# Transformer block: decayed squared-score attention with shared and routed expert layers

A Trainium2 kernel in raw Bass, and a series of changes to it. Each change is traced through the code, then its result is given.

Each engine runs its own instruction stream, and hand-written semaphore waits order the streams; `Passed` drops a wait whose count has already been seen. Steps below `T0` are setup. After that, 640 steps cover 32 pairs of batch and head, with 20 steps to a pair: the tensor queue issues `scores(n)` into PSUM banks 0 and 1, the scalar engine squares them into a ring of seven `A` buffers, and `values` follows four steps later into banks 2 and 3. Projections, transposes and expert matmuls are side jobs that rotate through PSUM banks 4 to 7, and `bank_of` makes each one wait until the bank's previous job has been read out. The SBUF tensor `U` is carved more than once, so attention buffers lie over setup buffers that have to be finished with first.

## The inputs

The reference program's inputs, by name, type and shape:

~~~text
L0_attn_x: float32 [4, 1024, 128]
L0_attn_w_attn: float32 [128, 2056]
L0_attn_w_proj: float32 [1024, 128]
L0_attn_ln_w: float32 [64]
L0_ffn_ln_g: float32 [128]
L0_ffn_ln_b: float32 [128]
L0_ffn_Wr: float32 [128, 7]
L0_ffn_W1: float32 [7, 128, 512]
L0_ffn_W3: float32 [7, 128, 512]
L0_ffn_W2: float32 [7, 512, 128]
L0_ffn_W1s: float32 [128, 512]
L0_ffn_W3s: float32 [128, 512]
L0_ffn_W2s: float32 [512, 128]
~~~

## The kernel

This version passes the check below. Parts that the changes do not touch are left out, as marked.

~~~python
import math
from contextlib import ExitStack
import numpy as np
import concourse.bass as bass
from concourse import mybir
from concourse.alu_op_type import AluOpType as ALU
B, T, C = 4, 1024, 128
NB = 8
NBLK = B * NB
KVH = 8
HD = 64
NE = 7
CAP = 366
SLOT = 384
FF = 512
LAG = 4
GUARD = 1e-15
CLAMP = 60.0
C_ID, C_UT, C_US, C_ONE, C_H, C_IM8, C_I384, C_COS, C_SIN = 0, 128, 256, 384, 512, 576, 584, 592, 1104
NCONST = 1616
NS, NA, NYG = 2, 7, 4
T0 = 232
NSTEP = 640
LASTT = T0 + NSTEP + 60
UNIT_END = (1, 5, 11, 19)
UNIT_START = (0, 2, 6, 12)
ES_AT = (0, 0, 64, 192)
MAXOPS = (0, 1, 4, 9)
FIRST_EXPERT, FIRST_COMBINE = 10, 340
FIRST = {154: ("proj", 0, 0), 158: ("proj", 0, 1), 162: ("proj", 0, 2), 165: ("q", 0, 0), 166: ("proj", 0, 3),
# ... lines 31 to 33 left out
    def __init__(self, engine):
        self.engine, self.at = engine, {}
    def wait_ge(self, sem, value):
        if self.at.get(sem.name, 0) < value:
            self.engine.wait_ge(sem, value)
            self.at[sem.name] = value
def step_of(n):
    p, r = divmod(n, 20)
    m = 0 if r < 2 else 1 if r < 6 else 2 if r < 12 else 3
    return p, m, r - UNIT_START[m]
def due(t, offset, first=0, last=31):
    p, r = divmod(t - T0 - offset, 20)
    return p if r == 0 and first <= p <= last else None
def side_jobs(t):
    if t < T0:
        return [FIRST[t]] if t in FIRST else []
    jobs = []
    for m, at in enumerate((5, 9, 15, 23)):
        if (p := due(t, at)) is not None:
            jobs.append(("max", p, m))
    for half, at in enumerate((47, 48)):
        if (p := due(t, at)) is not None:
            jobs.append(("fin", p, half))
    for half, at in enumerate((51, 52)):
        if (p := due(t, at)) is not None and p % 2 == 1:
            jobs.append(("wp", p // 2, half))
    for m, at in ((2, 0), (3, 2), (0, -14), (1, -8)):
        if (p := due(t, at, 0 if m > 1 else 1)) is not None:
            jobs.append(("q", p, m))
    for half, at in enumerate((-16, -14)):
        if (p := due(t, at, 2)) is not None and p % 2 == 0:
            jobs.append(("k", p // 2, half))
    for blk, at in enumerate((-38, -36, -34, -32, -30, -28, -20, -18)):
        if (p := due(t, at, 2)) is not None and p % 2 == 0:
            jobs.append(("proj", p // 2, blk))
    if (p := due(t, 1, FIRST_EXPERT, FIRST_EXPERT + NE - 1)) is not None:
        jobs.append(("xe", p - FIRST_EXPERT))
    for n in range(8):
        if (p := due(t, 4 + n, FIRST_EXPERT, FIRST_EXPERT + NE - 1)) is not None:
            jobs.append(("up", p - FIRST_EXPERT, n))
    for q in range(3):
        if (p := due(t, 14 + q, FIRST_EXPERT, FIRST_EXPERT + NE - 1)) is not None:
            jobs.append(("down", p - FIRST_EXPERT, q))
    return jobs
def ring_banks():
    bank, before, last, at = {}, {}, {}, 0
    for t in range(LASTT):
        ring = (6, 7) if t < T0 else (4, 5, 6, 7)
        for job in side_jobs(t):
            if job[0] == "down" and job[2] > 0:
                bank[job] = bank["down", job[1], 0]
                continue
            bank[job] = ring[at % len(ring)]
            at += 1
            before[job] = last.get(bank[job])
            last[bank[job]] = job
    return bank, before
def block_program(nc, x, w_qkv, w_gate, wvT, w_proj, ln_w2, ln_g, ln_b, wr, w1, w3, w2, w1s, w3s, w2s, const,
                  out):
    f32, f32r, u32, i32 = mybir.dt.float32, mybir.dt.float32r, mybir.dt.uint32, mybir.dt.int32
    ACT = mybir.ActivationFunctionType
    AX = mybir.AxisListType.X
    v, s, te, g, sy = nc.vector, nc.scalar, nc.tensor, nc.gpsimd, nc.sync
    xe_d = nc.dram_tensor("xe_d", (NE * SLOT, C), f32, kind="Internal").ap()
    ye_d = nc.dram_tensor("ye_d", (NE * SLOT, C), f32, kind="Internal").ap()
    k_d = nc.dram_tensor("k_d", (2, 64, T), f32, kind="Internal").ap()
    H_d = nc.dram_tensor("H_d", (B * KVH * NB, 128), f32, kind="Internal").ap()
    ctx = ExitStack()
    with ctx:
        def sb(name, cols, dt=f32):
            return ctx.enter_context(nc.sbuf_tensor(name, [128, cols], dt))
        def sem(name):
            return ctx.enter_context(nc.semaphore(name))
        def sems(names):
            return [sem(n) for n in names.split()]
        def bc(ap, axis, n):
            shape = list(ap.shape)
            shape.insert(axis, n)
            return ap.unsqueeze(axis).broadcast_to(shape)
        K_ = sb("consts", NCONST)
# ... lines 114 to 119 left out
        GB = sb("GB", 2)
        WR = sb("WR", 16)
        negG = sb("negG", 256)
        ES, EB = sb("ES", 384), sb("EB", 384)
        gk = sb("gk", 64)
        idx_s, idx_g = sb("idx_s", 64, u32), sb("idx_g", 64, u32)
        SM = sb("SM", 1024)
        YG = sb("YG", NYG * 128)
# ... lines 128 to 130 left out
        NU = 25472
        U = sb("U", NU)
        def carve(first):
            at = [first]
            def take(n):
                a = at[0]
                at[0] += n
                assert at[0] <= NU, at
                return U[:, a:a + n]
            return take
        take = carve(0)
        QK = [take(3072) for _ in range(2)]
        RAW0, ROT = take(384), take(384)
        Vt = [take(1024) for _ in range(2)]
        A = [take(512) for _ in range(NA)]
        RUN = [take(512) for _ in range(3)]
        D = [take(384) for _ in range(3)]
        take(512)
        Y = [take(1024) for _ in range(2)]
        YT = [take(1024) for _ in range(2)]
        HR = take(1024)
        EXPERTS = 20864
        take = carve(EXPERTS)
        EW = [take(512) for _ in range(3)]
        XE, XET, YE = take(384), take(384), take(384)
        GTe = take(1536)
        take = carve(0)
        W32 = take(2048)
        HL = take(64)
        take = carve(3072)
        RW_ = take(2048)
        wpr = take(1024)
        take = carve(6912)
        XC = [take(1024) for _ in range(2)]
        hT = take(4096)
        W1S, W3S, W2S = take(512), take(512), take(512)
        GT = [take(2048) for _ in range(2)]
        SIL = [take(512) for _ in range(2)]
        Z0 = GT[1][:, 0:896]
        take = carve(EXPERTS)
        hn = take(4096)
        wv_ = take(512)
        P = [ctx.enter_context(nc.psum_tensor(f"P{i}", [128, 512], f32)) for i in range(8)]
        s_c, s_w, s_hd, s_z, s_sc, s_ye, s_out, s_wp, s_ws, s_ew, s_xe, s_hr, s_k1 = sems(
            "s_c s_w s_hd s_z s_sc s_ye s_out s_wp s_ws s_ew s_xe s_hr s_k1")
        s_x = [sem(f"s_x{i}") for i in range(4)]
        s_kd = [sem(f"s_kd{i}") for i in range(2)]
        s_k0 = [sem(f"s_k0{i}") for i in range(2)]
        s_yg = [sem(f"s_yg{i}") for i in range(NYG)]
        p_xt, p_gate, p_ht, p_rt, p_ca, p_cb, p_sd, p_wv, p_wpe, p_cs, p_hc, p_tt, p_cn = sems(
            "p_xt p_gate p_ht p_rt p_ca p_cb p_sd p_wv p_wpe p_cs p_hc p_tt p_cn")
        p_s, p_av, p_q, p_k, p_proj, p_max, p_fin, p_wp, p_xe, p_up, p_dn = sems(
            "p_s p_av p_q p_k p_proj p_max p_fin p_wp p_xe p_up p_dn")
        a_wg, a_xth, a_ht, a_silu, a_wv, a_wh, a_wp, a_ex, a_hs, a_es, a_e1 = sems(
            "a_wg a_xth a_ht a_silu a_wv a_wh a_wp a_ex a_hs a_es a_e1")
        a_sq, a_qh, a_kh, a_raw, a_v, a_d, a_y, a_ysq, a_yt, a_xet, a_esilu, a_ye = sems(
            "a_sq a_qh a_kh a_raw a_v a_d a_y a_ysq a_yt a_xet a_esilu a_ye")
        v_z, v_wgl, v_st, v_ag, v_rs, v_xc, v_hn, v_xtl, v_gt, v_add, v_wl, v_hl, v_one = sems(
            "v_z v_wgl v_st v_ag v_rs v_xc v_hn v_xtl v_gt v_add v_wl v_hl v_one")
        v_ch, v_lg, v_na, v_z1, v_pre, v_lG, v_hc, v_ng, v_esd, v_es = sems(
            "v_ch v_lg v_na v_z1 v_pre v_lG v_hc v_ng v_esd v_es")
        v_ro, v_oh, v_tot, v_cnt, v_is, v_ig, v_e1, v_gk = sems("v_ro v_oh v_tot v_cnt v_is v_ig v_e1 v_gk")
        v_d, v_mx, v_ql, v_kl, v_cos, v_mred, v_f, v_wp, v_cmb, v_eg, v_cp = sems(
            "v_d v_mx v_ql v_kl v_cos v_mred v_f v_wp v_cmb v_eg v_cp")
        g_hn, g_sin, g_rot, g_sel, g_n1, g_n2 = sems("g_hn g_sin g_rot g_sel g_n1 g_n2")
        BANK, BEFORE = ring_banks()
        def read_out(job):
            kind, i = job[0], job[1]
            if kind == "proj":
                return v_cos, 8 * i + job[2] + 1
            if kind == "q":
                return v_ql, 4 * i + job[2] + 1
            if kind == "k":
                return v_kl, 2 * i + job[2] + 1
            if kind == "max":
                return v_mred, 4 * i + job[2] + 1
            if kind == "fin":
                return a_yt, 2 * i + job[2] + 1
            if kind == "wp":
                return v_wp, 2 * i + job[2] + 1
            if kind == "xe":
                return a_xet, i + 1
            if kind == "up":
                n = job[2]
                return (a_esilu, 4 * i + n + 1) if n < 4 else (v_eg, 4 * i + n - 3)
            return a_ye, i + 1
        x_v = x.rearrange("b (k p) c -> b p k c", p=128)
        out_v = out.rearrange("b (k p) c -> b p k c", p=128)
        acc_v = acc[:, :].rearrange("p (b k c) -> p b k c", b=B, k=NB)
# ... lines 220 to 222 left out
        RW = RW_.rearrange("p (a n) -> p a n", a=4)
# ... lines 224 to 228 left out
        RAW = [RAW0, K_[:, C_UT:C_ONE + 128]]
        M_ = [SM[:, 16 * i:16 * i + 16] for i in range(2)]
        sdn, srr, svv, shf, stm, sgg = ([SM[:, 64 + 32 * n + 16 * i:80 + 32 * n + 16 * i] for i in range(2)]
                                        for n in range(6))
        def norm_small(b):
            sm = SM[:, 64 * b:64 * b + 64]
            return sm[:, 8:24].rearrange("p (k a) -> p k a", a=2), [sm[:, 24 + 8 * i:32 + 8 * i] for i in range(4)]
        block = ctx.enter_context(nc.Block())
        @block.sync
        def _(eng):
# ... lines 239 to 265 left out
            def load_decay_row(p):
                r = (p // 8 * KVH + p % 8) * NB
                sp.wait_ge(s_hd, 32)
                if p:
                    sp.wait_ge(a_d, 4 * p)
                sy.dma_start(HR, H_d[r:r + NB, :].rearrange("k t -> (k t)").partition_broadcast(128)).then_inc(s_hr, 16)
            load_decay_row(0)
            def load_expert(e, up):
                if up:
                    sp.wait_ge(s_sc, 16 * 64)
                    sp.wait_ge(p_wpe, 2)
                    sp.wait_ge(p_up, 8 * e)
                    sy.dma_start(EW[0], w1[e]).then_inc(s_ew, 16)
                    sy.dma_start(EW[1], w3[e]).then_inc(s_ew, 16)
                    sp.wait_ge(p_xe, e)
                    sy.dma_start(XE.rearrange("p (a c) -> p a c", c=128), xe_v[e]).then_inc(s_xe, 16)
                else:
# ... lines 283 to 285 left out
            def store_out(b):
                for half in range(2):
                    sy.dma_start(out_v[b, :, 4 * half:4 * half + 4], acc_v[:, b, 4 * half:4 * half + 4]).then_inc(s_out, 16)
# ... lines 289 to 333 left out
        def _(eng):
            pe = Passed(eng)
            def bank_of(job):
                last = BEFORE[job]
                if last is not None:
                    pe.wait_ge(*read_out(last))
                elif BANK[job] == 4:
                    pe.wait_ge(v_add, 8)
                elif BANK[job] == 5:
                    pe.wait_ge(v_cnt, 1)
                elif BANK[job] == 6:
                    pe.wait_ge(a_wp, 1)
                else:
                    pe.wait_ge(a_wp, 2)
                return P[BANK[job]]
            def setup(t):
# ... lines 350 to 399 left out
                for gi in range(8):
                    for half in range(2):
                        if t == min(68 + 24 * gi + 6 * half, 231):
# ... lines 403 to 409 left out
                            if half == 1:
                                mm.then_inc(p_sd, 1)
                if t == 135:
                    pe.wait_ge(s_wp, 96)
                    for hh in range(2):
# ... lines 415 to 419 left out
                        for u in range(4):
                            mm = te.matmul(P[6 + hh][:, 64 * u:64 * u + 64], wv_[half, 128 * u:128 * u + 128],
                                           K_[half, C_H:C_H + 64], start=True, stop=True)
                        mm.then_inc(p_wv, 1)
                for i in range(2):
                    if t == 149 + i:
# ... lines 426 to 429 left out
                        for hh in range(2):
                            mm = te.matmul(P[6 + i][64 * hh:64 * hh + 64, :], HLm[half, :], wp_v[half, hh],
                                           start=True, stop=True)
                        mm.then_inc(p_wpe, 1)
                if t == 151:
                    pe.wait_ge(v_z1, 1)
                    pe.wait_ge(v_lg, 1)
                    te.matmul(P[5][:, 0:256], utri, RW[:, 3, 0:256], start=True, stop=True)
                    te.matmul(P[5][:, 256:512], ones, RW[:, 3, 0:256], start=True, stop=True).then_inc(p_cs, 1)
                if t == 166:
                    pe.wait_ge(v_hc, 1)
                    for i in range(2):
                        tr = te.transpose(P[5][:, 128 * i:128 * i + 128], Hc[:, 128 * i:128 * i + 128], ident)
                    tr.then_inc(p_hc, 1)
                if t == 184:
                    pe.wait_ge(v_oh, 1)
                    pe.wait_ge(a_hs, 1)
                    te.matmul(P[5][:, :], ones, RW_[:, 1536:2048], start=True, stop=True).then_inc(p_tt, 1)
                if t == 186:
                    pe.wait_ge(v_tot, 1)
                    te.matmul(P[5][:, :], ustr, RW_[:, 1536:2048], start=True, stop=True).then_inc(p_cn, 1)
            def side(job):
                kind = job[0]
                if kind == "proj":
# ... lines 454 to 457 left out
                    for n, (xt, w) in enumerate(((XTh, Wh), (XTh, Wl), (XTl, Wh))):
                        mm = te.matmul(pb[:, :], xt[:, o:o + 128], w[:, 512 * hu:512 * hu + 512], start=n == 0, stop=n == 2)
                    mm.then_inc(p_proj, 1)
                elif kind == "q":
                    p, m = job[1:]
# ... lines 463 to 466 left out
                    for kb in range(2):
                        tr = te.transpose(pb[:, 128 * kb:128 * kb + 128], qk[:, 2 * m + kb, 128 * hu:128 * hu + 128], ident)
                    tr.then_inc(p_q, 1)
                elif kind == "k":
                    u, half = job[1:]
                    qk = QK[u % 2].rearrange("p (k n) -> p k n", k=NB)
                    pb = bank_of(job)
                    pe.wait_ge(g_rot, 8 * u + 4 * half + 4)
                    for q in range(4):
                        tr = te.transpose(pb[:, 128 * q:128 * q + 128], qk[:, 4 * half + q, 256:384], ident)
                    tr.then_inc(p_k, 1)
                elif kind == "max":
                    p, m = job[1:]
                    pb = bank_of(job)
                    pe.wait_ge(v_mx, 16 * p + MAXOPS[m] + max(2 * m + 1, 1))
                    for q in range(4):
                        tr = te.transpose(pb[:, 128 * q:128 * q + 128], RUN[(4 * p + m) % 3][:, 128 * q:128 * q + 128], ident)
                    tr.then_inc(p_max, 1)
                elif kind == "fin":
                    p, half = job[1:]
                    pb = bank_of(job)
                    pe.wait_ge(g_n2, p + 1)
                    for q in range(4):
                        o = 512 * half + 128 * q
                        tr = te.transpose(pb[:, 128 * q:128 * q + 128], Y[p % 2][:, o:o + 128], ident)
                    tr.then_inc(p_fin, 1)
                elif kind == "wp":
                    u, half = job[1:]
                    h = 2 * u % 8
                    pb = bank_of(job)
                    pe.wait_ge(a_yt, 4 * u + 4)
                    for q in range(4):
                        o = 512 * half + 128 * q
                        for pp in range(2):
                            mm = te.matmul(pb[:, 128 * q:128 * q + 128], YT[pp][:, o:o + 128],
                                           Wp[:, 128 * (h + pp):128 * (h + pp) + 128], start=pp == 0, stop=pp == 1)
                    mm.then_inc(p_wp, 1)
                elif kind == "xe":
                    e = job[1]
                    pb = bank_of(job)
                    pe.wait_ge(s_xe, 16 * (e + 1))
                    for q in range(3):
                        tr = te.transpose(pb[:, 128 * q:128 * q + 128], XE[:, 128 * q:128 * q + 128], ident)
                    tr.then_inc(p_xe, 1)
                elif kind == "up":
                    e, n = job[1:]
                    w, f = n // 4, n % 4
                    pb = bank_of(job)
                    pe.wait_ge(a_xet, e + 1)
                    pe.wait_ge(s_ew, 48 * (e + 1))
                    te.matmul(pb[:, 0:384], EW[w][:, 128 * f:128 * f + 128], XET, start=True, stop=True).then_inc(p_up, 1)
                else:
                    e, q = job[1:]
# ... lines 520 to 524 left out
                    if q == 2:
                        mm.then_inc(p_dn, 1)
            def scores(n):
                p, m, j = step_of(n)
# ... lines 529 to 532 left out
                if last:
                    rq = rq.rearrange("p (a t) -> p a t", a=2)[:, :, 128:256]
                pe.wait_ge(a_qh, un + 1)
                pe.wait_ge(v_ql, un + 1)
                if ki == 0:
# ... lines 538 to 542 left out
                    pe.wait_ge(a_silu, 32)
                    pe.wait_ge(v_gt, 32)
                else:
                    pe.wait_ge(a_sq, n - NS + 1)
                te.matmul(P[si][:, 0:cols], Kh[ki][:, 128 * j:128 * j + 128], rq, start=True, stop=False)
                te.matmul(P[si][:, 0:cols], Kl[ki][:, 128 * j:128 * j + 128], rq, start=False, stop=True).then_inc(p_s, 1)
            def values(n):
                p, m, j = step_of(n)
                un, u, hu = 4 * p + m, p // 2, p % 2
                last = j == 2 * m + 1
                a_ = A[n % NA]
                vt = Vt[u % 2].rearrange("p (k n d) -> p k n d", k=NB, d=64)[:, j, hu]
                ob = P[2 + un // 2 % 2]
                if j == 0 and m % 2 == 0:
                    if un < 4:
                        pe.wait_ge(a_silu, 32)
                        pe.wait_ge(v_gt, 32)
                    else:
                        pe.wait_ge(a_y, un // 2 - 1)
                pe.wait_ge(a_v, 8 * u + j + 1)
                if j >= 2 * m:
                    pe.wait_ge(v_d, 2 * un + j - 2 * m + 1)
                else:
                    pe.wait_ge(a_sq, n + 1)
                for kb in range(1 if last else 0, 2):
                    for hd in range(2):
                        at = 128 * hd if last else 256 * hd + 128 * kb
                        o = 256 * (m % 2) + 128 * kb + 64 * hd
                        mm = te.matmul(ob[:, o:o + 64], a_[:, at:at + 128], vt, start=j == kb == hd == 0,
                                       stop=last and hd == 1)
                mm.then_inc(p_av, 1)
            for t in range(LASTT):
                n = t - T0
                if t < T0:
                    setup(t)
                for job in side_jobs(t):
                    side(job)
                if 0 <= n < NSTEP:
                    scores(n)
                if 0 <= n - LAG < NSTEP:
                    values(n - LAG)
        @block.scalar
        def _(eng):
            ac = Passed(eng)
            ac.wait_ge(s_w, 64)
            s.activation(Wgh[:, :], WR[:, 8:16], ACT.Copy).then_inc(a_wg, 1)
            def setup(t):
                for b in range(B):
                    for i in range(2):
                        o = 1024 * b + 512 * i
                        if t == 24 + 28 * b + 4 * i:
                            ac.wait_ge(p_xt, 2 * b + i + 1)
                            s.activation(XTh[:, o:o + 512], P[6][:, :], ACT.Copy).then_inc(a_xth, 1)
                        if t == 38 + 28 * b + 4 * i:
                            ac.wait_ge(p_ht, 2 * b + i + 1)
# ... lines 598 to 604 left out
                if t == 135:
                    for hh in range(2):
                        ac.wait_ge(p_wv, hh + 1)
                        s.activation(W4[:, :, 384 + 64 * hh:448 + 64 * hh],
                                     P[6 + hh][:, 0:256].rearrange("p (u n) -> p u n", u=4), ACT.Copy).then_inc(a_wv, 1)
                if t == 136:
                    ac.wait_ge(v_na, 1)
                    s.activation(RW[:, 1, 0:256], RW[:, 3, 256:512], ACT.Exp).then_inc(a_ex, 1)
                if t in (137, 139, 141, 143):
                    o = 256 * (t - 137)
                    ac.wait_ge(a_wv, 2)
                    s.activation(Wh[:, o:o + 512], W32[:, o:o + 512], ACT.Copy).then_inc(a_wh, 1)
                if t in (149, 150):
                    i = t - 149
                    ac.wait_ge(p_wpe, i + 1)
                    s.activation(Wp[:, 512 * i:512 * i + 512], P[6 + i][:, :], ACT.Copy).then_inc(a_wp, 1)
                if t == 167:
                    ac.wait_ge(p_hc, 1)
                    s.activation(Hs, P[5][:, 0:256], ACT.Copy).then_inc(a_hs, 1)
                if t == 171:
                    ac.wait_ge(v_esd, 1)
# ... lines 626 to 629 left out
            def decays(p, m):
                un = 4 * p + m
                b, h = p // 8, p % 8
                ac.wait_ge(s_hr, 16 * (p + 1))
                ac.wait_ge(v_ng, 1)
                if un < 3:
                    ac.wait_ge(p_sd, 8)
                    ac.wait_ge(p_cb, 32)
                    ac.wait_ge(p_rt, 4)
                else:
                    ac.wait_ge(v_d, 2 * (un - 3) + 2)
                for k2 in range(2):
                    n = NB * KVH * b + KVH * (2 * m + k2) + h
                    lo, hi = (0, 256) if k2 == 0 else (256, 384)
                    ex = s.activation(D[un % 3][:, lo:hi], HR[:, 256 * m + 128 * k2:256 * m + 256], ACT.Exp,
                                      bias=negG[:, n:n + 1])
                ex.then_inc(a_d, 1)
            def side(job):
                kind = job[0]
                if kind == "proj":
                    u, blk = job[1:]
                    idx, pb = 8 * u + blk, P[BANK[job]]
                    vt = Vt[u % 2].rearrange("p (k n d) -> p k n d", k=NB, d=64)[:, blk]
                    ac.wait_ge(p_proj, idx + 1)
                    ac.wait_ge(g_sin, idx if idx <= 8 else idx - 1)
                    if u == 1:
                        ac.wait_ge(p_cn, 1)
                    s.activation(RAW[blk % 2 if u > 0 else 0], pb[:, 0:384], ACT.Copy).then_inc(a_raw, 1)
                    ac.wait_ge(v_one, 2)
                    if u > 1:
                        ac.wait_ge(p_av, 40 * (u - 1))
                    s.activation(vt[:, :, 0:63], pb[:, 384:512].rearrange("p (n d) -> p n d", d=64)[:, :, 0:63],
                                 ACT.Copy).then_inc(a_v, 1)
                elif kind == "q":
                    p, m = job[1:]
                    un, pb = 4 * p + m, P[BANK[job]]
                    ac.wait_ge(p_q, un + 1)
                    if un >= 3:
                        last = un - 3
                        ac.wait_ge(p_s, 20 * (last // 4) + UNIT_END[last % 4] + 1)
                    for hd in range(2):
                        cp = s.activation(Qt[un % 3][0:64, 256 * hd:256 * hd + 256], pb[64 * hd:64 * hd + 64, 0:256], ACT.Copy)
                    cp.then_inc(a_qh, 1)
                elif kind == "k":
                    u, half = job[1:]
                    ac.wait_ge(p_k, 2 * u + half + 1)
                    if u:
                        ac.wait_ge(p_s, 20 * (2 * u - 1))
                    s.activation(Kh[0][:, 512 * half:512 * half + 512], P[BANK[job]][:, :], ACT.Copy).then_inc(a_kh, 1)
                elif kind == "fin":
                    p, half = job[1:]
                    ac.wait_ge(p_fin, 2 * p + half + 1)
                    ac.wait_ge(v_f, 15 * p + 3)
                    s.activation(YT[p % 2][:, 512 * half:512 * half + 512], P[BANK[job]][:, :], ACT.Copy).then_inc(a_yt, 1)
                elif kind == "xe":
                    e = job[1]
                    ac.wait_ge(p_xe, e + 1)
                    ac.wait_ge(p_up, 8 * e)
                    s.activation(XET, P[BANK[job]][:, 0:384], ACT.Identity, scale=GB[:, 0:1],
                                 bias=GB[:, 1:2]).then_inc(a_xet, 1)
                elif kind == "up" and job[2] < 4:
                    e, f = job[1:]
                    ac.wait_ge(p_up, 8 * e + f + 1)
                    ac.wait_ge(p_dn, e)
                    s.activation(GTe[:, 384 * f:384 * f + 384], P[BANK[job]][:, 0:384], ACT.Silu).then_inc(a_esilu, 1)
                elif kind == "down" and job[2] == 2:
                    e = job[1]
                    ac.wait_ge(p_dn, e + 1)
                    ac.wait_ge(s_ye, 16 * e)
                    s.activation(YE, P[BANK[job]][:, 0:384], ACT.Copy).then_inc(a_ye, 1)
            def square(n):
                p, m, j = step_of(n)
                b, h = p // 8, p % 8
                cols = 256 if j == 2 * m + 1 else 512
                a_, ps = A[n % NA], P[n % NS]
                ac.wait_ge(p_s, n + 1)
                if n >= NA:
                    q, m0, j0 = step_of(n - NA)
                    ac.wait_ge(v_mx, 16 * q + MAXOPS[m0] + max(j0, 1))
                if j < 2 * m:
                    c = ES_AT[m] + 16 * m * b + KVH * j + h
                    ac.wait_ge(v_es, 1)
                    s.activation(a_, ps[:, :], ACT.Square, scale=ES[:, c:c + 1], bias=EB[:, c:c + 1]).then_inc(a_sq, 1)
                else:
                    s.activation(a_[:, 0:cols], ps[:, 0:cols], ACT.Square, scale=0.125).then_inc(a_sq, 1)
            for t in range(LASTT):
                n = t - T0
                if t < T0:
                    setup(t)
                if t == T0:
                    decays(0, 0)
                    decays(0, 1)
                for i, at in enumerate((10, 24)):
                    if (p := due(t, at)) is not None:
                        ac.wait_ge(p_av, 20 * p + UNIT_END[2 * i + 1] + 1)
                        if p > 1:
                            ac.wait_ge(p_fin, 2 * (p - 2) + 2)
                        s.activation(Y[p % 2][:, 512 * i:512 * i + 512], P[2 + i][:, :], ACT.Copy).then_inc(a_y, 1)
                for job in side_jobs(t - 1):
                    side(job)
                if (p := due(t, 32)) is not None:
                    u = p // 2
                    ac.wait_ge(g_n1, p + 1)
                    ac.wait_ge(p_wp, 2 * u)
                    s.activation(YT[p % 2][:, 0:1008].rearrange("p (n d) -> p n d", d=63),
                                 Y[p % 2].rearrange("p (n d) -> p n d", d=64)[:, :, 0:63], ACT.Square).then_inc(a_ysq, 1)
                for m, at in ((2, 2), (3, 4), (0, -12), (1, -6)):
                    if (p := due(t, at, 0 if m > 1 else 1)) is not None:
                        decays(p, m)
                if 0 <= n < NSTEP:
                    square(n)
        @block.vector
        def _(eng):
# ... lines 743 to 801 left out
            def chain(op):
                nonlocal links
                op.then_inc(v_ch, 1)
                links += 1
# ... lines 806 to 887 left out
            def route():
# ... lines 889 to 891 left out
                OH = oh_flat.rearrange("p (a k e) -> p a k e", a=2, e=8)
# ... lines 893 to 1000 left out
            def setup(t):
# ... lines 1002 to 1018 left out
                for gi in range(8):
                    if t == min(80 + 24 * gi, 231):
                        o = 512 * gi
                        ve.wait_ge(p_sd, gi + 1)
                        v.tensor_tensor(acc[:, o:o + 512], P[4][:, :], acc[:, o:o + 512], ALU.add).then_inc(v_add, 1)
                if t in (138, 140, 142, 144):
                    o = 256 * (t - 138)
# ... lines 1026 to 1038 left out
            def side(job):
                kind = job[0]
                if kind == "max":
                    p, m = job[1:]
                    ve.wait_ge(p_max, 4 * p + m + 1)
                    v.tensor_reduce(M_[p % 2].rearrange("p (k a) -> p a k", a=2)[:, :, 2 * m:2 * m + 2],
                                    P[BANK[job]][:, :].rearrange("p (a k t) -> p a k t", a=2, k=2), AX,
                                    ALU.max).then_inc(v_mred, 1)
                elif kind == "wp":
                    u, half = job[1:]
                    o = 1024 * (u // 4) + 512 * half
                    ve.wait_ge(p_wp, 2 * u + half + 1)
                    ve.wait_ge(v_add, 8)
                    ve.wait_ge(v_wp, 2 * u + half)
                    ve.wait_ge(v_cmb, added)
                    v.tensor_tensor(acc[:, o:o + 512], P[BANK[job]][:, :], acc[:, o:o + 512], ALU.add).then_inc(v_wp, 1)
                elif kind == "up" and job[2] >= 4:
                    e, f = job[1], job[2] - 4
                    gt = GTe[:, 384 * f:384 * f + 384]
                    ve.wait_ge(p_up, 8 * e + f + 5)
                    ve.wait_ge(a_esilu, 4 * e + f + 1)
                    v.tensor_tensor(gt, gt, P[BANK[job]][:, 0:384], ALU.mult).then_inc(v_eg, 1)
            def side_after_act(job):
                kind = job[0]
                if kind == "proj":
                    u, blk = job[1:]
                    idx = 8 * u + blk
                    ve.wait_ge(a_v, idx + 1)
                    if u == 1:
                        ve.wait_ge(p_wpe, 2)
                        ve.wait_ge(s_hd, 32)
                    if u > 1:
                        ve.wait_ge(p_q, 8 * (u - 1))
                        ve.wait_ge(p_k, 2 * (u - 1))
                    v.tensor_tensor(QK[u % 2].rearrange("p (k n d) -> p k n d", k=NB, d=64)[:, blk],
                                    P[BANK[job]][:, 0:384].rearrange("p (n d) -> p n d", d=64), bc(cos[:, blk], 1, 6),
                                    ALU.mult).then_inc(v_cos, 1)
                elif kind == "q":
                    p, m = job[1:]
                    un, pb = 4 * p + m, P[BANK[job]]
                    ve.wait_ge(a_qh, un + 1)
                    for hd in range(2):
                        cols = slice(256 * hd, 256 * hd + 256)
# ... lines 1082 to 1084 left out
                elif kind == "k":
                    u, half = job[1:]
                    cols = slice(512 * half, 512 * half + 512)
                    ve.wait_ge(a_kh, 2 * u + half + 1)
                    v.tensor_tensor(Kl[0][:, cols], P[BANK[job]][:, :], Kh[0][:, cols].bitcast(f32),
                                    ALU.subtract).then_inc(v_kl, 1)
            def maxima(n):
# ... lines 1092 to 1096 left out
                at = 16 * p + MAXOPS[m]
                ve.wait_ge(a_sq, n + 1)
                if j >= 2 * m:
                    a3 = a_[:, 0:cols].rearrange("p (a t) -> p a t", a=2)
# ... lines 1101 to 1110 left out
                if j == 1:
                    a0 = A[(n - 1) % NA]
                    ve.wait_ge(p_max, un - 2)
                    if m == 0:
                        a03 = a0.rearrange("p (a t) -> p a t", a=2)
                        v.tensor_copy(r3[:, :, 0:128], a03[:, :, 0:128]).then_inc(v_cp, 1)
                        v.tensor_tensor(r3[:, :, 128:256], a03[:, :, 128:256],
                                        a_[:, 0:256].rearrange("p (a t) -> p a t", a=2), ALU.max).then_inc(v_mx, 1)
                    else:
                        v.tensor_tensor(run, a0, a_, ALU.max).then_inc(v_mx, 1)
                    return
                ve.wait_ge(v_mx, at + j - 1)
                if last:
                    v.tensor_tensor(r3[:, :, 128:256], r3[:, :, 128:256],
                                    a_[:, 0:256].rearrange("p (a t) -> p a t", a=2), ALU.max).then_inc(v_mx, 1)
                else:
                    v.tensor_tensor(run, run, a_, ALU.max).then_inc(v_mx, 1)
# ... lines 1128 to 1183 left out
            def normalise(b):
                mv, (_, _, _, rs) = norm_small(b)
                po.wait_ge(v_xc, b + 1)
                po.wait_ge(v_rs, 12 * (2 * b + 2))
                for k in range(NB):
                    o = 1024 * b + 128 * k
                    nm = g.tensor_scalar(hn[:, o:o + 128], XC[b % 2][:, 128 * k:128 * k + 128], mv[:, k, 0:1],
                                         rs[:, k:k + 1], ALU.subtract, ALU.mult)
                nm.then_inc(g_hn, 1)
# ... lines 1193 to 1276 left out
def kernel(**inputs):
# ... lines 1278 to 1303 left out
    args = [nc.dram_tensor(n, a.shape, mybir.dt.from_np(a.dtype), kind="ExternalInput").ap() for n, a in arrays.items()]
    out = nc.dram_tensor("out_0", (B, T, C), mybir.dt.float32, kind="ExternalOutput").ap()
# ... lines 1306 to 1309 left out
~~~

## The check

Each version is built for the chip and then run in the instruction-level simulator with its race detector on. The run must end, and the outputs must be finite and agree with the reference within bounds. A version can fail by a data race (a PSUM bank conflict among them), a semaphore race, a deadlock, NaN or inf, wrong values, a read of memory that it has not written, or a refusal by the build. The simulator fills memory that was never written with NaN and refuses most reads of bytes that still belong to an earlier tile.

## Change 1, to the kernel above

This one passes the check and is taken as given; a later change starts from it.

~~~diff
--- before.py
+++ after.py
@@ -179,12 +179,12 @@
         s_yg = [sem(f"s_yg{i}") for i in range(NYG)]
         p_xt, p_gate, p_ht, p_rt, p_ca, p_cb, p_sd, p_wv, p_wpe, p_cs, p_hc, p_tt, p_cn = sems(
             "p_xt p_gate p_ht p_rt p_ca p_cb p_sd p_wv p_wpe p_cs p_hc p_tt p_cn")
-        p_s, p_av, p_q, p_k, p_proj, p_max, p_fin, p_wp, p_xe, p_up, p_dn = sems(
-            "p_s p_av p_q p_k p_proj p_max p_fin p_wp p_xe p_up p_dn")
+        p_s, p_av, p_q, p_k, p_proj, p_max, p_y, p_fin, p_wp, p_xe, p_up, p_dn = sems(
+            "p_s p_av p_q p_k p_proj p_max p_y p_fin p_wp p_xe p_up p_dn")
         a_wg, a_xth, a_ht, a_silu, a_wv, a_wh, a_wp, a_ex, a_hs, a_es, a_e1 = sems(
             "a_wg a_xth a_ht a_silu a_wv a_wh a_wp a_ex a_hs a_es a_e1")
-        a_sq, a_qh, a_kh, a_raw, a_v, a_d, a_y, a_ysq, a_yt, a_xet, a_esilu, a_ye = sems(
-            "a_sq a_qh a_kh a_raw a_v a_d a_y a_ysq a_yt a_xet a_esilu a_ye")
+        a_sq, a_qh, a_kh, a_raw, a_v, a_d, a_nt, a_y, a_ysq, a_yt, a_xet, a_esilu, a_ye = sems(
+            "a_sq a_qh a_kh a_raw a_v a_d a_nt a_y a_ysq a_yt a_xet a_esilu a_ye")
         v_z, v_wgl, v_st, v_ag, v_rs, v_xc, v_hn, v_xtl, v_gt, v_add, v_wl, v_hl, v_one = sems(
             "v_z v_wgl v_st v_ag v_rs v_xc v_hn v_xtl v_gt v_add v_wl v_hl v_one")
         v_ch, v_lg, v_na, v_z1, v_pre, v_lG, v_hc, v_ng, v_esd, v_es = sems(
~~~

## Change 2, on top of change 1

~~~diff
--- before.py
+++ after.py
@@ -51,6 +51,9 @@
     for m, at in enumerate((5, 9, 15, 23)):
         if (p := due(t, at)) is not None:
             jobs.append(("max", p, m))
+    for i, at in enumerate((11, 25)):
+        if (p := due(t, at)) is not None:
+            jobs.append(("y", p, i))
     for half, at in enumerate((47, 48)):
         if (p := due(t, at)) is not None:
             jobs.append(("fin", p, half))
@@ -145,7 +148,7 @@
         A = [take(512) for _ in range(NA)]
         RUN = [take(512) for _ in range(3)]
         D = [take(384) for _ in range(3)]
-        take(512)
+        NT = take(512)
         Y = [take(1024) for _ in range(2)]
         YT = [take(1024) for _ in range(2)]
         HR = take(1024)
@@ -204,6 +207,8 @@
                 return v_kl, 2 * i + job[2] + 1
             if kind == "max":
                 return v_mred, 4 * i + job[2] + 1
+            if kind == "y":
+                return a_y, 2 * i + job[2] + 1
             if kind == "fin":
                 return a_yt, 2 * i + job[2] + 1
             if kind == "wp":
@@ -482,6 +487,13 @@
                     for q in range(4):
                         tr = te.transpose(pb[:, 128 * q:128 * q + 128], RUN[(4 * p + m) % 3][:, 128 * q:128 * q + 128], ident)
                     tr.then_inc(p_max, 1)
+                elif kind == "y":
+                    p, i = job[1:]
+                    pb = bank_of(job)
+                    pe.wait_ge(a_nt, 4 * p + 2 * i + 2)
+                    for q in range(4):
+                        tr = te.transpose(pb[:, 128 * q:128 * q + 128], NT[:, 128 * q:128 * q + 128], ident)
+                    tr.then_inc(p_y, 1)
                 elif kind == "fin":
                     p, half = job[1:]
                     pb = bank_of(job)
@@ -552,24 +564,24 @@
                 last = j == 2 * m + 1
                 a_ = A[n % NA]
                 vt = Vt[u % 2].rearrange("p (k n d) -> p k n d", k=NB, d=64)[:, j, hu]
-                ob = P[2 + un // 2 % 2]
-                if j == 0 and m % 2 == 0:
-                    if un < 4:
+                ob = P[2 + un % 2]
+                if j == 0:
+                    if un < 2:
                         pe.wait_ge(a_silu, 32)
                         pe.wait_ge(v_gt, 32)
                     else:
-                        pe.wait_ge(a_y, un // 2 - 1)
+                        pe.wait_ge(a_nt, un - 1)
                 pe.wait_ge(a_v, 8 * u + j + 1)
                 if j >= 2 * m:
                     pe.wait_ge(v_d, 2 * un + j - 2 * m + 1)
                 else:
                     pe.wait_ge(a_sq, n + 1)
-                for kb in range(1 if last else 0, 2):
-                    for hd in range(2):
-                        at = 128 * hd if last else 256 * hd + 128 * kb
-                        o = 256 * (m % 2) + 128 * kb + 64 * hd
-                        mm = te.matmul(ob[:, o:o + 64], a_[:, at:at + 128], vt, start=j == kb == hd == 0,
-                                       stop=last and hd == 1)
+                for hd in range(2):
+                    if last:
+                        o, r = ob[64 * hd:64 * hd + 64, 128:256], a_[:, 128 * hd:128 * hd + 128]
+                    else:
+                        o, r = ob[64 * hd:64 * hd + 64, 0:256], a_[:, 256 * hd:256 * hd + 256]
+                    mm = te.matmul(o, vt, r, start=j == 0, stop=last)
                 mm.then_inc(p_av, 1)
             for t in range(LASTT):
                 n = t - T0
@@ -676,6 +688,11 @@
                     if u:
                         ac.wait_ge(p_s, 20 * (2 * u - 1))
                     s.activation(Kh[0][:, 512 * half:512 * half + 512], P[BANK[job]][:, :], ACT.Copy).then_inc(a_kh, 1)
+                elif kind == "y":
+                    p, i = job[1:]
+                    ac.wait_ge(p_y, 2 * p + i + 1)
+                    ac.wait_ge(p_fin, 2 * (p - 2) + 2)
+                    s.activation(Y[p % 2][:, 512 * i:512 * i + 512], P[BANK[job]][:, :], ACT.Copy).then_inc(a_y, 1)
                 elif kind == "fin":
                     p, half = job[1:]
                     ac.wait_ge(p_fin, 2 * p + half + 1)
@@ -705,6 +722,7 @@
                 ac.wait_ge(p_s, n + 1)
                 if n >= NA:
                     q, m0, j0 = step_of(n - NA)
+                    ac.wait_ge(p_av, n - NA + 1)
                     ac.wait_ge(v_mx, 16 * q + MAXOPS[m0] + max(j0, 1))
                 if j < 2 * m:
                     c = ES_AT[m] + 16 * m * b + KVH * j + h
@@ -719,12 +737,13 @@
                 if t == T0:
                     decays(0, 0)
                     decays(0, 1)
-                for i, at in enumerate((10, 24)):
+                for m, at in enumerate((6, 10, 16, 24)):
                     if (p := due(t, at)) is not None:
-                        ac.wait_ge(p_av, 20 * p + UNIT_END[2 * i + 1] + 1)
-                        if p > 1:
-                            ac.wait_ge(p_fin, 2 * (p - 2) + 2)
-                        s.activation(Y[p % 2][:, 512 * i:512 * i + 512], P[2 + i][:, :], ACT.Copy).then_inc(a_y, 1)
+                        un = 4 * p + m
+                        ac.wait_ge(p_av, 20 * p + UNIT_END[m] + 1)
+                        ac.wait_ge(p_y, 2 * p + m // 2)
+                        s.activation(NT[:, 256 * (m % 2):256 * (m % 2) + 256], P[2 + un % 2][:, 0:256],
+                                     ACT.Copy).then_inc(a_nt, 1)
                 for job in side_jobs(t - 1):
                     side(job)
                 if (p := due(t, 32)) is not None:
~~~

The change makes `values` accumulate its product transposed, copies each unit into `NT`, and adds a "y" job that transposes `NT` back for `Y`. Two things are to be checked: whether the start flags in `values` keep both 64-partition halves of a bank accumulating correctly, and whether `a_nt`, `p_y` and `a_y` order every reuse of `NT`, of `P[2]` and `P[3]`, and of the ring bank.

Each `hd` writes `ob[64 * hd:64 * hd + 64, 0:256]` with `start=j == 0`. The Trainium skill, in "PSUM — Partial Sum Buffer", says that such a start clears the written bits of the whole bank, but only in the 32-partition quadrants written. The halves 0:64 and 64:128 share no quadrant, so neither start disturbs the other. Later blocks add, and the last block, with `j` at least 1, adds into columns 128:256 only. Both halves accumulate correctly.

A copy into `NT` waits for `p_y, 2 * p + m // 2`, the number of "y" jobs before its pair, so the old contents have been transposed. The job waits for `a_nt, 4 * p + 2 * i + 2`, both halves of its pair. A unit's first matmul waits for `a_nt, un - 1`, which covers unit `un - 2`, the last user of that bank. The copy into `Y` waits for `p_y`, and `read_out` returns its count, `a_y, 2p + i + 1`. Units end at tensor steps 5, 9, 15 and 23, copies run at scalar steps 6, 10, 16 and 24, and jobs come at 11 and 25, so each of these waits looks backward.

Verdict: it passes the check.

Result: the version passed the check.

## Change 3, on top of change 2

~~~diff
--- before.py
+++ after.py
@@ -570,7 +570,7 @@
                         pe.wait_ge(a_silu, 32)
                         pe.wait_ge(v_gt, 32)
                     else:
-                        pe.wait_ge(a_nt, un - 1)
+                        pe.wait_ge(a_y, un // 2 - 1)
                 pe.wait_ge(a_v, 8 * u + j + 1)
                 if j >= 2 * m:
                     pe.wait_ge(v_d, 2 * un + j - 2 * m + 1)
~~~

The change makes the first matmul of each unit in `values` wait on `a_y` at `un // 2 - 1` instead of on `a_nt` at `un - 1`. Two things are to be checked: whether the copy of unit `un - 2` into `NT` is ordered before that matmul overwrites `P[2 + un % 2]`, and whether `a_y` can reach the awaited count without later tensor work.

Count `un // 2 - 1` covers "y" pairs only up to `un // 2 - 2`, while unit `un - 2` lies in the next pair, so for m = 0, 1 and 3 `a_y` alone does not order its copy. Other tensor waits do. For m = 1 and m = 3, an earlier "y" job (steps 20p + 5 and 20p + 11, against 20p + 6 and 20p + 16) has waited for `a_nt` at 4p and 4p + 2, exactly `un - 1`. For m = 2, `values` waits for `a_sq, n + 1`, hence for `square(20p + 6)`, which follows the copy in that scalar step. For m = 0, `scores(20p + 4)` has waited for `a_sq` at 20p + 3, hence `square(20p + 2)`; the copy came at step 20p - 4. The Trainium skill's "PSUM — Partial Sum Buffer" calls the scalar queue strict FIFO, so each copy precedes its square.

For m = 0 and 1 the awaited "y" job is at tensor step 20p - 9 and its `Y` copy at scalar step 20p - 8. For m = 2 and 3 they are at 20p + 5 and 20p + 6. The matmuls start at 20p + 4, 6, 10 and 16, so no wait needs later tensor work. Units 2 and 3 wait for count 0.

Verdict: it passes the check.

Result: the version passed the check.

## Change 4, on top of change 2

~~~diff
--- before.py
+++ after.py
@@ -207,8 +207,6 @@
                 return v_kl, 2 * i + job[2] + 1
             if kind == "max":
                 return v_mred, 4 * i + job[2] + 1
-            if kind == "y":
-                return a_y, 2 * i + job[2] + 1
             if kind == "fin":
                 return a_yt, 2 * i + job[2] + 1
             if kind == "wp":
~~~

The change deletes the "y" case from `read_out`, so that a "y" job takes the function's final return, `a_ye, i + 1`. Two things are to be checked: whether the wait that `bank_of` then makes implies that the job's bank has been copied into `Y`, and whether `a_ye` can reach that count before the waiting tensor queue has to proceed.

For a "y" job, `job[1]` is `p`, so the next job in its bank waits for `a_ye` at `p + 1`. The copy into `Y` increments `a_y`; only the copy into `YE`, after an expert's "down" job, increments `a_ye`. For `p` = 0 the `Y` copy is at scalar step `T0 + 12` and the first `YE` copy at `T0 + 217`, on one in-order queue, so this wait does imply that the bank was copied. `a_ye` ends at `NE` = 7, so from `p` = 7 the wait could never pass, but `p` = 0 is met first.

Job ("y", 0, 0) is at step `T0 + 11`. After it come ("q", 1, 1) and ("proj", 1, 5) at 12, ("max", 0, 2) at 15 and ("q", 1, 2) at 20. The fourth takes the same bank of the four-bank ring and waits for `a_ye` at 1, while `a_ye` is 0.

That increment needs `p_dn` from the "down" job at `T0 + 216`, behind the stuck transpose in the tensor queue. The scalar engine also stops at `square(20)`, which needs `p_s` at 21 from `scores(20)`, issued after that transpose. The circle is closed.

Verdict: it deadlocks.

Result: the version deadlocked.

~~~text
DeadlockException: Deadlock detected!
simulate(): machine quiescent with 15 timeline(s) still parked — deadlock:
  Core 0: ACT waits for PE, PE waits for ACT.
  Core 0: ACT is stuck at I-8275 (EventSemaphore, just before kernel.py:730): p_s (Sem138) is 20 and must be >= 21. PE I-1283 (Matmult, kernel.py:558) would add 1, but comes 7 instructions after I-1273, where PE is stuck; 619 more instructions would add to it.
  Core 0: PE is stuck at I-1273 (Matmult, kernel.py:471): a_ye (Sem173) is 0 and must be >= 1. ACT I-9539 (Activation, kernel.py:714) would add 1, but comes 792 instructions after I-8275, where ACT is stuck; 6 more instructions would add to it.
[cut]
~~~
